# A change to a kernel

A Trainium2 kernel in raw Bass. Each change is traced through the code before it is run; then its result is given, and at the end why.

## The inputs

From the reference program:

~~~python
kernel_name = 'mk_seq_postln_d2_jaxref_r8_69c835'
~~~

The reference program's inputs, by name, type and shape:

~~~text
L0_attn_x: float32 [8, 256, 256]
L0_attn_W_Q: float32 [16, 128, 256]
L0_attn_W_K: float32 [16, 128, 256]
L0_attn_W_V: float32 [16, 128, 256]
L0_attn_W_O: float32 [16, 256, 128]
L0_ffn_gate_w: float32 [256, 32]
L0_ffn_wg: float32 [32, 256, 96]
L0_ffn_wu: float32 [32, 256, 96]
L0_ffn_wd: float32 [32, 96, 256]
L0_ffn_sg: float32 [256, 192]
L0_ffn_su: float32 [256, 192]
L0_ffn_sd: float32 [192, 256]
L1_attn_in_proj_w: float32 [1160, 256]
L1_attn_conv_w: float32 [640, 4]
L1_attn_conv_b: float32 [640]
L1_attn_dt_bias: float32 [8]
L1_attn_A_log: float32 [8]
L1_attn_D: float32 [8]
L1_attn_norm_w: float32 [512]
L1_attn_out_proj_w: float32 [256, 512]
L1_ffn_gate_w: float32 [16, 256]
L1_ffn_expert_up_w: float32 [16, 352, 256]
L1_ffn_expert_down_w: float32 [16, 256, 176]
L1_ffn_shared_up_w: float32 [704, 256]
L1_ffn_shared_down_w: float32 [256, 352]
~~~

## The kernel

This version passes the check below. Parts that the changes do not touch are left out, as marked.

~~~python
from collections import namedtuple
from contextlib import ExitStack
import concourse.bass as bass
from concourse import mybir
F32 = mybir.dt.float32
F32R = mybir.dt.float32r
I32 = mybir.dt.int32
ALU = mybir.AluOpType
ACT = mybir.ActivationFunctionType
AX = mybir.AxisListType
P = 128
BATCH, SEQ, D = 8, 256, 256
T = BATCH * SEQ
TILES = T // P
DC = D // P
BANK = 512
LN_EPS = 1e-5
QUAD = 4
QUADS = TILES // QUAD
HEADS, DH = 16, 128
HG = 2
GROUPS = HEADS // HG
PAIRS = BATCH // 2
UNITS = PAIRS * HG * 2
# ... lines 25 to 30 stand in the diff
OUT = -1e30
SENTINEL = -2e30
TAKEN = -3e30
L0 = dict(layer=0, experts=32, width=96, shared=192, top=6, rows=32, reuse=3)
L1 = dict(layer=1, experts=16, width=176, shared=352, top=4, groups=4, top_groups=2, rows=16, reuse=11)
LAYERS = L0, L1
for _l in LAYERS:
    _l["lead"] = -(-_l["shared"] // P)
    _l["tiles"] = _l["lead"] + _l["experts"] * _l["width"] // P
    _l["combs"] = _l["experts"] * _l["rows"] // P
E, NH, HP, NS, TAPS = 512, 8, 64, 64, 4
EJ = E // P
CJ = EJ + 1
PT = 2 * SEQ
SSM_EPS = 1e-6
ROW = 3 * P
TOP_BYTES = 32512
IN_JOBS = 10
PART = 256
IN_ITEM = L0["tiles"]
L1_ITEM = IN_ITEM + -(-IN_JOBS // 3)
SPLITS = 8
ITEMS = SPLITS * (GROUPS - 1)
assert L1_ITEM + L1["tiles"] <= ITEMS
LAG = 2
HALF = P // 2
ROUTED_QUADS = range(3)
def tiles_of(f, q):
    return f["lead"] if f is L1 and q in ROUTED_QUADS else f["tiles"]
STEP_LIST = [(f, q, j) for f in LAYERS for q in range(QUADS) for j in range(tiles_of(f, q))]
STEPS = len(STEP_LIST)
def step(s):
    return STEP_LIST[s]
def first_step(f, q):
    return STEP_LIST.index((f, q, 0))
def turn_no(f, q):
    return QUADS + q - len(ROUTED_QUADS) if f is L1 else q
def shared(s):
    f, _, j = step(s)
    return j < f["lead"]
def packed(s):
    f, _, j = step(s)
    return f["shared"] % P == HALF and j == f["shared"] // P
def ups(s):
    return sum(not packed(i) for i in range(s + 1))
def rows_of(s):
    return slice(HALF, P) if packed(s) else slice(0, P)
def combed(s):
    return sum(not shared(i) for i in range(s + 1))
def comb_blocks():
    for f in LAYERS:
        for q in range(QUADS):
            for m in range(f["combs"] if tiles_of(f, q) > f["lead"] else 0):
                s0 = first_step(f, q) + f["lead"] + m * f["reuse"]
                yield f, q, m, s0, s0 + f["reuse"] - 1
COMBS = list(comb_blocks())
def comb_block(s):
    f, q, j = step(s)
    return (QUADS * L0["combs"] if f is L1 else 0) + (q - (len(ROUTED_QUADS) if f is L1 else 0)) * f["combs"] + (j - f["lead"]) // f["reuse"]
def comb_landed(k):
    return sum(16 * (P // COMBS[i][0]["rows"]) for i in range(k % 2, k + 1, 2))
# ... lines 92 to 105 left out
LAST_ROWS = slice(HALF, HALF + REST)
# ... lines 107 to 153 left out
for _o, _i in sorted(ticks_of_slots(LAST_MARKS).items()):
    SLOTS_AT.setdefault(_i, []).append((PAIRS - 1, _o))
def slots_at(i):
    return [(p, o) for p, o in SLOTS_AT.get(i, ()) if NORM <= o < END]
def program(nc, x_rows, x_cols, attn_w, l0_gate, l1_gate, w_all, l1_w, ssm_cols, out_w, out):
    with ExitStack() as ctx:
        def sem(name):
            return ctx.enter_context(nc.semaphore(name))
        def dram(name, shape):
            return nc.dram_tensor(name, shape, F32, kind="Internal").ap()
        def hold(eng, semaphore, count):
            if not isinstance(count, int) or count > 0:
                eng.wait_ge(semaphore, count)
                eng.sem_inc(held, 1)
        held = sem("held")
        def wait(eng, semaphore, count):
            if not isinstance(count, int) or count > 0:
                eng.wait_ge(semaphore, count)
        class Region:
            def __init__(self, at):
                self.at = at
            def __call__(self, name, shape, dt=F32):
                size = 4
                for n in shape[1:]:
                    size *= n
                t = nc.alloc_sbuf_tensor_at(name, shape, dt, offset=self.at)
                self.at += -(-size // 64) * 64
                assert self.at <= nc.sbuf_usable_end, (name, self.at)
                return t
        keep = Region(nc.sbuf_base + 64 - nc.sbuf_base % 64)
        ident = keep("ident", [P, P])
        causal_at = keep.at
        causal = keep("causal", [P, 2 * P])
        x = keep("x", [P, TILES, D])
        xT_at = keep.at
        xT_hi = keep("xT_hi", [P, DC, T], F32R)
        xT_lo = keep("xT_lo", [P, DC, T], F32R)
        stats = keep("stats", [P, TILES, 6])
        mv = keep("mv", [P, TILES, 2])
        var, rstd, rtmp = (keep(n, [P, TILES]) for n in ("var", "rstd", "rtmp"))
        psum = ctx.enter_context(nc.psum_tensor("psum", [P, 8, BANK], F32))
        x_loaded = sem("x_loaded")
        const_ready = sem("const_ready")
        ZEROS, TABLES, SENTINELS = 5, 12, 15
        r = Region(keep.at)
        xT_raw = r("xT_raw", [P, DC, T])
        aw_raw = r("aw_raw", [P, WA])
        aw_hi = r("aw_hi", [P, WA], F32R)
        aw_lo = r("aw_lo", [P, WA], F32R)
        qT_first, kT_first = (r(n, [P, 2, HG, 2, P]) for n in ("qT_first", "kT_first"))
        qT_hi, qT_lo = (r(n, [P, 2, HG, 2, P], F32R) for n in ("qT_hi", "qT_lo"))
        kT_hi, kT_lo = (r(n, [P, 2, HG, 2 * SEQ], F32R) for n in ("kT_hi", "kT_lo"))
        v_hi, v_lo = (r(n, [P, 2, 2, HG * DH], F32R) for n in ("v_hi", "v_lo"))
        v_second = r("v_second", [P, 2, 2, HG * DH])
        s_sb = r("s_sb", [P, 2, 3 * P])
        p_sb = r("p_sb", [P, 3, 3 * P])
        pT_hi, pT_lo = (r(n, [P, 2, 2 * P], F32R) for n in ("pT_hi", "pT_lo"))
        pT_last = r("pT_last", [P, 2, P])
        zT_hi, zT_lo = (r(n, [P, 2, SEQ], F32R) for n in ("zT_hi", "zT_lo"))
        neg_max, row_sum, row_inv = (r(n, [P, 3, 2]) for n in ("neg_max", "row_sum", "row_inv"))
# ... lines 214 to 219 stand in the diff
        p_ready, r_ready, p_scaled = sem("p_ready"), sem("r_ready"), sem("p_scaled")
        pT_ready, pT_hi_ready, pT_lo_ready = sem("pT_ready"), sem("pT_hi_ready"), sem("pT_lo_ready")
# ... lines 222 to 227 stand in the diff
            lag_t, lag_v, lag_o = 2, 3, 4
            for i in range(UNITS + lag_o):
                jobs = []
                bp = i // (2 * HG)
                if i < UNITS - 2 * HG:
                    jobs = [(bp + 1, j) for j in ((0, 1), (2,), (3, 4), (5,))[i % 4]]
                elif UNITS - 3 <= i < UNITS - 3 + JOBS and next_group:
                    jobs = [(PAIRS, i - (UNITS - 3))]
                yield i, jobs[:1], jobs[1:], i if i < UNITS else None, *(i - g if 0 <= i - g < UNITS else None for g in (lag_t, lag_v, lag_o))
        def token_tile(bank, i):
            return bank.rearrange("p (b i t) -> p b i t", b=2, i=2)[:, :, i, :]
        def unit(u):
            return u // (2 * HG), u % (2 * HG) // 2, u % 2
        top_at = (nc.sbuf_usable_end - TOP_BYTES) // 64 * 64
        assert r.at <= top_at
        low = Region(keep.at)
        gated, act_sb = low("gated", [P, 2, BANK]), low("act_sb", [P, 2, BANK])
        act_hi, act_lo = low("act_hi", [P, 2, BANK], F32R), low("act_lo", [P, 2, BANK], F32R)
        over = Region(keep.at)
        xb = over("xb", [P, XB_RING, D])
        xbT = over("xbT", [P, 2, DC, BLOCK])
        b_act, b_gated = over("b_act", [P, 2, 2 * BLOCK]), over("b_gated", [P, 2, 2 * BLOCK])
        assert over.at <= low.at
        assert 2 * DC == BW_RING == UNITS_IN and max(BW, 2 * D) <= REGION
        bw = nc.alloc_sbuf_tensor_at("bw", [P, BW_RING, T], F32, offset=xT_at)
        assert OUT_RING == BW_RING and BW <= 2 * BANK
        b_outs = nc.alloc_sbuf_tensor_at("b_out", [P, OUT_RING, T], F32, offset=xT_at)
        b_out = b_outs[:, :, 2 * BANK:2 * BANK + D]
        og = nc.alloc_sbuf_tensor_at("og", [P, UNITS_IN, T], F32, offset=xT_at)
        stage = Region(top_at)
        raw_stage = stage("raw_stage", [P, 2, 3 * PART])
        split_stage = stage("split_stage", [P, 2, 3, 2, PART], F32R)
        high = Region(top_at)
        GU_RING, D_RING = 3, 3
        gu_w = high("gu_w", [P, GU_RING, 2, 2, PART], F32R)
        d_w = high("d_w", [P, D_RING, 2, PART], F32R)
        high.at = max(high.at, stage.at)
        zeros = nc.alloc_sbuf_tensor_at("zeros", [P, 1, BANK], F32, offset=high.at)
        comb = high("comb", [P, 2, BANK])
        gate_w = [{n: high(f"l{i}_gate_{n}", [P, DC * f["experts"]], dt) for n, dt in (("raw", F32), ("hi", F32R), ("lo", F32R))}
                  for i, f in enumerate(LAYERS)]
        logit, score, weight, comb_tok = (high(n, [P, QUAD, 32]) for n in ("logit", "score", "weight", "comb_tok"))
        choices = [high(f"l{i}_choice", [P, QUAD, f["experts"] + 8]) for i, f in enumerate(LAYERS)]
        chosen = high("chosen", [P, QUAD, SEL])
        top8, group_top8 = high("top8", [P, QUAD, 8]), high("group_top8", [P, QUAD, 8])
        group_choice, group_chosen = high("group_choice", [P, QUAD, 16]), high("group_chosen", [P, QUAD, 16])
        row_stat = high("row_stat", [P, QUAD])
        combT, logitT = high("combT", [32, BANK]), high("logitT", [32, BANK])
        small = Region(causal_at)
        cols = small("cols", [P, CJ * (TAPS + 1) + 2 * EJ + 2])
        ones_col, a_col = small("ones_col", [P, 1]), small("a_col", [P, 1])
        dt_tok = small("dt_tok", [P, 4, NH])
        mean_sq, rms, rms_tmp = (small(n, [P, 4]) for n in ("mean_sq", "rms", "rms_tmp"))
        IN_RING, DECAY_RING, MIXES = 3, 2, 4
        in_w = low("in_w", [P, IN_RING, 2, PART], F32R)
        square, square_sum = low("square", [P, PT]), low("square_sum", [P, PT])
        ow_hi, ow_lo = low("ow_hi", [P, EJ, D], F32R), low("ow_lo", [P, EJ, D], F32R)
        ow_raw = low("ow_raw", [P, EJ, D])
        start_row = low("start_row", [P, 2, 3, P])
        conv = low("conv", [P, CJ, PT])
# ... lines 288 to 299 left out
        ones, before = tables("ones", [P, P]), tables("before", [P, P])
# ... lines 301 to 376 left out
        def per_row(t):
            return t.rearrange("p (i a) -> p i a", a=1)
        def norm_banks(n, q):
            if n == 0:
                return C_BANK, D_BANK
            if n == 1:
                return A_BANK, B_BANK
            return (C_BANK if q >= ROUTED_QUADS[-1] else D_BANK), D_BANK
        def gu_bank(n):
            return GU_BANK + n % 2
        def up_w(n, c, i):
            a, b = PIECES[i]
            return bw[:, n % BW_RING, c * UP + a:c * UP + b]
        def down_w(n, i):
            return bw_last[0:HALF + REST, n % BW_RING, :] if i else bw[:, n % BW_RING, DC * UP:BW]
        def unit_rows(u):
            return u // (TOP // 2), (2 * (u % (TOP // 2)), 2 * (u % (TOP // 2)) + 1)
        def gate_banks(layer):
            return (D_BANK, D_BANK, D_BANK) if layer else (C_BANK, D_BANK, C_BANK)
        def proj_bank(k):
            if k >= JOB_G:
                return (A_BANK, B_BANK)[(k - JOB_G) % 2]
            return (A_BANK, B_BANK)[k % 2]
        def hT_bank(t):
            return (A_BANK, B_BANK)[t % 2]
        def in_job(k):
            return IN_ITEM + k // 3, k % 3
        def blocks_stored(eng):
            pairs = -(-BLOCKS // 2)
            for i in range(2):
                eng.wait_ge(b_stored[i], 16 * len(range(i, pairs, 2)))
        block = ctx.enter_context(nc.Block())
        @block.sync
        def _(sp):
            def raw_load(n, k):
                src = w_all[n] if isinstance(n, int) else w_all[bass.ds(n, 1)].rearrange("a p w -> p (a w)")
                sp.dma_start(raw_stage[:, k % 2, :], src).then_inc(raw_loaded[k % 2], 16)
            def split_store(n, k):
                dst = w_split[n] if isinstance(n, int) else w_split[bass.ds(n, 1)].rearrange("a p w -> p (a w)")
                sp.wait_ge(split_lo, n + 1)
                sp.dma_start(dst, split_stage[:, k % 2].rearrange("p j s w -> p (j s w)").bitcast(F32)).then_inc(split_stored[k % 2], 16)
            def zero(n):
                by_part = xs.rearrange("(n p r) d -> n p (r d)", p=P, r=ZERO_ROWS // P)
                dst = by_part[n] if isinstance(n, int) else by_part[bass.ds(n, 1)].rearrange("a p w -> p (a w)")
                sp.dma_start(dst.rearrange("p (a w) -> p a w", w=BANK), zeros[:].to_broadcast([P, ZERO_ROWS // P * D // BANK, BANK])) \
                    .then_inc(xs_zeroed, 16)
            def splits(g):
                for k in range(SPLITS):
                    if k < ZEROED:
                        zero(ZEROED * g + k)
                    n = SPLITS * g + k
                    split_store(n, k)
                    if not isinstance(g, int) or n + 2 < ITEMS:
                        raw_load(n + 2, k)
                    if k == 1:
                        sp.wait_ge(aw_split, 4 * (g + 1))
                        if isinstance(g, int):
                            sp.dma_start(aw_raw[:], attn_w[g + 1]).then_inc(aw_loaded, 16)
                        else:
                            sp.dma_start(aw_raw[:], attn_w[bass.ds(g + 1, 1)].rearrange("a p n -> p (a n)")).then_inc(aw_loaded, 16)
            for q in range(PAIRS):
# ... lines 438 to 444 stand in the diff
            for k in range(2):
                raw_load(k, k)
            sp.wait_ge(const_ready, ZEROS)
            splits(0)
            with sp.Fori(1, GROUPS - 2) as g:
                splits(g)
            splits(GROUPS - 2)
            for k in range(2):
                sp.wait_ge(split_stored[k], 16 * (ITEMS // 2))
            def item(s):
                f, _, j = step(s)
                return (L1_ITEM if f["layer"] else 0) + j
            def parts(n, a, b):
                return w_split[n].rearrange("p (j w) -> p j w", j=3)[:, a:b]
            def gu_load(s):
                if s >= GU_RING:
                    if packed(s - GU_RING):
                        sp.wait_ge(g_ready, s - GU_RING + 1)
                    else:
                        sp.wait_ge(u_ready, ups(s - GU_RING))
                sp.dma_start(gu_w[:, s % GU_RING].rearrange("p j s w -> p j (s w)").bitcast(F32), parts(item(s), 0, 2)).then_inc(gu_loaded[s % GU_RING], 16)
            def d_load(s):
                if s >= D_RING:
                    sp.wait_ge(down_done, s - D_RING + 1)
                sp.dma_start(d_w[:, s % D_RING].rearrange("p s w -> p (s w)").bitcast(F32), parts(item(s), 2, 3).rearrange("p j w -> p (j w)")) \
                    .then_inc(d_loaded[s % D_RING], 16)
            def comb_store(f, q):
                sp.wait_ge(combT_copied, turn_no(f, q) + 1)
                sp.dma_start(comb_dram[f["layer"]][:, q * BANK:(q + 1) * BANK], combT[0:f["experts"], :]).then_inc(comb_stored, 16)
            def comb_load(k):
                f, q, m, _, _ = COMBS[k]
                n = f["rows"]
                if k >= 2:
                    sp.wait_ge(comb_done, combed(COMBS[k - 2][4]))
                sp.wait_ge(comb_stored, 16 * (turn_no(f, q) + 1))
                for e in range(P // n):
                    src = comb_dram[f["layer"]][m * (P // n) + e, q * BANK:(q + 1) * BANK]
                    sp.dma_start(comb[e * n:(e + 1) * n, k % 2, :], src.partition_broadcast(n)).then_inc(comb_loaded[k % 2], 16)
            def in_load(p, k):
                n = IN_JOBS * p + k
                if n >= IN_RING:
                    sp.wait_ge(proj_ready, n - IN_RING + 1)
                a, part = in_job(k)
                sp.dma_start(in_w[:, n % IN_RING].rearrange("p s w -> p (s w)").bitcast(F32), parts(a, part, part + 1).rearrange("p j w -> p (j w)")) \
                    .then_inc(in_loaded[n % IN_RING], 16)
            def later_move(p):
                sp.wait_ge(conv_ready, CJ * p + 1)
                sp.dma_start(later[:], conv[NS:2 * NS, EJ, :]).then_inc(later_moved, 16)
            def rows_store(p):
                sp.wait_ge(rows_ready, p + 1)
                sp.dma_start(decay_dram[p], rows[:].rearrange("h b c -> h (b c)")).then_inc(rows_stored, 16)
            def decay_load(p, hd):
                g = p * NH + hd
                if hd == 0:
                    sp.wait_ge(rows_stored, 16 * p + 16)
                if g >= DECAY_RING:
                    sp.wait_ge(since_ready, g - DECAY_RING + 1)
                sp.dma_start(decay_all[:, g % DECAY_RING, :], decay_dram[p, hd ^ 1].partition_broadcast(P)).then_inc(decay_loaded[g % DECAY_RING], 16)
            def store(q):
                sp.wait_ge(ln_done[3], q + 1)
                sp.dma_start(out.rearrange("(i p) d -> p i d", p=P)[:, QUAD * q:QUAD * (q + 1), :], x[:, QUAD * q:QUAD * (q + 1), :]).then_inc(stored, 16)
            rows_of = {}
            def first_row_of(n):
                key = n // 8
                if key not in rows_of:
# ... lines 510 to 513 left out
                    _, rows_of[key] = nc.values_load_multi_w_load_instructions(
# ... lines 515 to 543 left out
            for i, t in enumerate(TICKS):
# ... lines 545 to 578 left out
                for k, (f, _, m, s0, _) in enumerate(COMBS):
# ... lines 580 to 593 left out
        def _(pool):
            pool.memset(ident[:], 0.0).then_inc(const_ready, 1)
            pool.memset(causal[:], 0.0).then_inc(const_ready, 1)
            pool.wait_ge(const_ready, 2)
            pool.affine_select(out=ident[:], in_=ident[:], compare_op=ALU.not_equal, fill=1.0, base=0,
                               pattern=[[-1, P]], channel_multiplier=1).then_inc(const_ready, 1)
            pool.affine_select(out=causal[:, P:2 * P], in_=causal[:, P:2 * P], compare_op=ALU.is_ge, fill=MASKED,
                               base=0, pattern=[[-1, P]], channel_multiplier=1).then_inc(const_ready, 1)
            pool.memset(zeros[:], 0.0).then_inc(const_ready, 1)
            def low_part(g, part):
                pool.wait_ge(aw_hi_done, 4 * g + part + 1)
                w = slice(part * WK, (part + 1) * WK)
                pool.tensor_tensor(aw_lo[:, w], aw_raw[:, w], aw_hi[:, w].bitcast(F32), ALU.subtract).then_inc(aw_split, 1)
# ... lines 607 to 621 left out
            for part in range(3):
                low_part(0, part)
            pool.memset(bw_last[0:HALF], 0.0).then_inc(const_ready, 1)
            pool.memset(prefix[:], 0.0).then_inc(const_ready, 1)
            pool.memset(ones[:], 1.0).then_inc(const_ready, 1)
            pool.wait_ge(const_ready, TABLES - 4)
            pool.affine_select(out=before[:], in_=ones[:], compare_op=ALU.is_gt, fill=0.0, base=0,
                               pattern=[[1, P]], channel_multiplier=-1).then_inc(const_ready, 1)
            pool.iota(region_start[:], pattern=[[REGION, SLOT]], base=1, channel_multiplier=0,
                      allow_small_or_imprecise_dtypes=True).then_inc(const_ready, 1)
            pool.iota(block_no[:], pattern=[[0, 1]], base=0, channel_multiplier=1, allow_small_or_imprecise_dtypes=True).then_inc(const_ready, 1)
            pool.iota(block_row[:], pattern=[[0, 1]], base=0, channel_multiplier=BLOCK, allow_small_or_imprecise_dtypes=True).then_inc(const_ready, 1)
# ... lines 634 to 637 left out
            for i in range(2):
                pool.memset(choices[i][:], SENTINEL).then_inc(const_ready, 1)
            pool.memset(group_choice[:], SENTINEL).then_inc(const_ready, 1)
# ... lines 641 to 647 left out
                pool.wait_ge(comb_loaded[comb_block(s) % 2], comb_landed(comb_block(s)))
                pool.tensor_tensor(act_sb[:, s % 2, :], act_sb[:, s % 2, :], comb[:, comb_block(s) % 2, :], ALU.mult).then_inc(comb_done, 1)
            def ssm_constants():
                pool.wait_ge(o_added, LAST_OUT)
                for b in range(2):
                    pool.memset(start_row[:, b, 1, :], 0.0)
                    for i in (0, 2):
                        pool.tensor_copy(start_row[:, b, i, :], ident[:])
                pool.memset(ones_col[:], 1.0).then_inc(start_ready, 1)
            def out_low():
                pool.wait_ge(ow_hi_done, 1)
                pool.tensor_tensor(ow_lo[:], ow_raw[:], ow_hi[:].bitcast(F32), ALU.subtract).then_inc(ow_split, 1)
            def mixes(p, hd):
                g = NH * p + hd
                pool.wait_ge(since_ready, g + 1)
                pool.wait_ge(gram_copied, 2 * p + 2)
                pool.tensor_tensor(mix[:, g % MIXES], mix[:, g % MIXES], gram[:], ALU.mult).then_inc(mix_ready, 1)
            def square_add(p, j):
                pool.wait_ge(square_ready, EJ * p + j + 1)
                pool.tensor_tensor(square_sum[:], square_sum[:], square[:], ALU.add).then_inc(square_added, 1)
            def scatter(q, v):
                if q == 0 and v == 0:
                    pool.wait_ge(xs_zeroed, 16 * ZEROED * (GROUPS - 1))
                if v == 0:
                    pool.wait_ge(placed, q + 1)
                tile, k = QUAD * q + v // TOP, v % TOP
                pool.indirect_dma_start(xs, bass.IndirectOffsetOnAxis(ap=row_of[:, tile, k:k + 1], axis=0), x[:, tile, :], None) \
                    .then_inc(scattered[q], 16)
            def gather(u):
                if u == 0:
                    blocks_stored(pool)
                    pool.wait_ge(weighed, len(ROUTED_QUADS))
                wait(pool, combined, u - UNITS_IN + 1)
                tile, ks = unit_rows(u)
                for j, k in enumerate(ks):
                    pool.indirect_dma_start(og[:, u % UNITS_IN, j * D:(j + 1) * D], None, os, bass.IndirectOffsetOnAxis(ap=back_of[:, tile, k:k + 1], axis=0)) \
                        .then_inc(og_loaded[u % UNITS_IN], 16)
            for i, t in enumerate(TICKS):
                if t.gate is not None and t.gate < BREAK and not shared(t.gate):
                    combine(t.gate)
                for q in ROUTED_QUADS:
                    for v in range(QUAD_ROWS):
                        if i == SCATTERED[q][v]:
                            scatter(q, v)
                if t.gate == 4:
                    ssm_constants()
                if t.gate == 9:
                    out_low()
                for p, o in slots_at(i):
                    for hd in range(NH):
                        if o == 13 + 2 * hd:
                            mixes(p, hd)
                    for j in range(1, EJ):
                        if o == 20 + 4 * j:
                            square_add(p, j)
            for u in range(UNITS_OUT):
                gather(u)
        @block.scalar
        def _(act):
            def tokens_high(q):
                act.wait_ge(tokens_loaded[q], 16)
# ... lines 709 to 716 stand in the diff
                act.wait_ge(raw_loaded[k % 2], 16 * ((SPLITS // 2) * g + k // 2 + 1))
                wait(act, split_stored[k % 2], 16 * ((SPLITS // 2) * g + k // 2))
                act.activation(split_stage[:, k % 2, :, 0, :], raw_stage[:, k % 2, :].rearrange("p (j w) -> p j w", j=3), ACT.Copy).then_inc(split_hi, 1)
            def qkv_high(g, bp, j):
                n = g * (PAIRS * JOBS) + bp * JOBS + j
                act.wait_ge(qkv_ready, n + 1)
                bank = psum[:, QKV_BANK + j % 2, :]
                if j >= 2 * HG:
                    act.activation(v_hi[:, bp % 2, j - 2 * HG, :], bank[:, 0:HG * DH], ACT.Copy).then_inc(qkv_hi, 1)
                elif j % 2:
                    act.activation(kT_first[:, bp % 2, j // 2], token_tile(bank, 0), ACT.Copy)
                    act.activation(kT_hi[:, bp % 2, j // 2, :], bank, ACT.Copy).then_inc(qkv_hi, 1)
                else:
                    act.activation(qT_hi[:, bp % 2, j // 2], token_tile(bank, 1), ACT.Copy).then_inc(qkv_hi, 1)
            def ln_high(n, q, c):
                act.wait_ge(lnT_ready[n], 2 * q + c + 1)
                act.activation(xT_hi[:, c, q * BANK:(q + 1) * BANK], psum[:, norm_banks(n, q)[c], :], ACT.Copy).then_inc(lnT_hi[n], 1)
            def gate_logits_copy(f, q):
                gi, e = QUADS * f["layer"] + q, f["experts"]
                act.wait_ge(logitT_ready, gi + 1)
                wait(act, logits_ready, gi)
                act.activation(logitT[0:e, :], psum[0:e, gate_banks(f["layer"])[0], :], ACT.Copy).then_inc(logitT_copied, 1)
            def gate_score(f, q):
                gi, e = QUADS * f["layer"] + q, f["experts"]
                wait(act, comb_ready, gi)
                if f["top"] == 6:
                    act.wait_ge(logits_ready, gi + 1)
                    logits = psum[:, gate_banks(f["layer"])[1], 0:QUAD * e].rearrange("p (i e) -> p i e", e=e)
                    act.activation(score[:, :, 0:e], logits, ACT.Sigmoid).then_inc(score_ready, 1)
                else:
                    act.wait_ge(shifted, q + 1)
                    act.activation(score[:, :, 0:e], weight[:, :, 0:e], ACT.Exp).then_inc(score_ready, 1)
            def group(g, next_group, split, norm):
                for i, jobs, more_jobs, u_s, u_t, u_v, u_o in attn_schedule(next_group):
                    if i == 2:
                        wait(act, o_ready, g * (2 * PAIRS))
                        high_part(g, 3)
                    if 10 <= i < 13 and next_group:
                        act.wait_ge(qkv_ready, (g + 1) * (PAIRS * JOBS) - (3, 2, 0)[i - 10])
                        high_part(g + 1, i - 10)
                    if u_s is not None:
                        u = u_s
                        act.wait_ge(s_masked, g * UNITS + u + 1)
                        if u >= 3:
                            act.wait_ge(pT_ready, g * UNITS + u - 2)
                        act.activation(p_sb[:, u % 3, 0:P], s_sb[:, u % 2, 0:P], ACT.Exp, bias=neg_max[:, u % 3, 0:1], scale=-1.0,
                                       accum_out=row_sum[:, u % 3, 0:1])
                        act.activation(p_sb[:, u % 3, P:3 * P], s_sb[:, u % 2, P:3 * P], ACT.Exp, bias=neg_max[:, u % 3, 1:2], scale=-1.0,
                                       accum_out=row_sum[:, u % 3, 1:2]).then_inc(p_ready, 1)
                    for bp, j in jobs:
                        qkv_high(g, bp, j)
                    if u_t is not None:
                        u = u_t
                        act.wait_ge(pT_ready, g * UNITS + u + 1)
                        act.activation(pT_last[:, u % 2, :], psum[:, PT_BANK, 2 * P:3 * P], ACT.Copy)
                        act.activation(pT_hi[:, u % 2, :], psum[:, PT_BANK, 0:2 * P], ACT.Copy).then_inc(pT_hi_ready, 1)
                    if u_v is not None:
                        u = u_v
                        act.wait_ge(z_ready, g * UNITS + u + 1)
                        act.activation(zT_hi[:, u % 2, :], psum[:, Z_BANK, 0:SEQ], ACT.Copy).then_inc(z_hi_ready, 1)
# ... lines 777 to 788 left out
            for part in range(3):
                high_part(0, part)
# ... lines 791 to 935 left out
        def _(dve):
# ... lines 937 to 941 left out
            def inverse_root(root, value, tmp):
                chained(dve.tensor_scalar(root.bitcast(I32), value.bitcast(I32), 1, None, ALU.logical_shift_right))
                chained(dve.tensor_scalar(root.bitcast(I32), root.bitcast(I32), -1, 0x5f3759df, ALU.mult, ALU.add))
                for _ in range(3):
# ... lines 946 to 952 left out
            def qkv_low(g, bp, j):
# ... lines 954 to 959 left out
                elif j % 2:
# ... lines 961 to 974 left out
            def ln_root(q):
                i = slice(QUAD * q, QUAD * (q + 1))
# ... lines 977 to 982 left out
            def ln_low(n, q, c):
                t = slice(q * BANK, (q + 1) * BANK)
                dve.wait_ge(lnT_hi[n], 2 * q + c + 1)
                dve.tensor_tensor(xT_lo[:, c, t], psum[:, norm_banks(n, q)[c], :], xT_hi[:, c, t].bitcast(F32), ALU.subtract).then_inc(lnT_lo[n], 1)
            def gate_read(f, q):
# ... lines 988 to 990 left out
                dve.wait_ge(const_ready, SENTINELS)
# ... lines 992 to 1016 left out
            def gate_choose(f, q):
# ... lines 1018 to 1031 left out
                if f is L1 and q in ROUTED_QUADS:
                    tiles, to = slice(QUAD * q, QUAD * (q + 1)), share[:, QUAD * q:QUAD * (q + 1), :]
# ... lines 1034 to 1055 left out
            def group(g, next_group, norm):
                for i, jobs, more_jobs, u_s, u_t, u_v, u_o in attn_schedule(next_group):
                    if u_s is not None:
# ... lines 1059 to 1062 left out
                        dve.tensor_tensor_reduce(s_sb[:, u % 2, 0:P], psum[:, S_BANK + u % 2, 0:P], causal[:, P:2 * P], -SCALE, 3e38,
                                                 ALU.add, ALU.min, neg_max[:, u % 3, 0:1])
                        dve.tensor_tensor_reduce(s_sb[:, u % 2, P:3 * P], psum[:, S_BANK + u % 2, P:3 * P], causal[:], -SCALE, 3e38,
# ... lines 1066 to 1088 left out
                    if u_o is not None and unit(u_o)[1] == HG - 1:
                        bp, _, b = unit(u_o)
# ... lines 1091 to 1113 left out
            dve.wait_ge(const_ready, 4)
# ... lines 1115 to 1119 left out
            def rows_placed(q):
                tiles = slice(QUAD * q, QUAD * (q + 1))
# ... lines 1122 to 1146 left out
            def rows_back(q):
                tiles = slice(QUAD * q, QUAD * (q + 1))
# ... lines 1149 to 1155 left out
            def weights_of(q):
                tiles = slice(QUAD * q, QUAD * (q + 1))
# ... lines 1158 to 1202 left out
            def add_down(s):
                f, q, _ = step(s)
# ... lines 1205 to 1400 left out
        def _(pe):
            def qkv_job(g, bp, j):
                n = g * (PAIRS * JOBS) + bp * JOBS + j
                if not isinstance(n, int) or n >= 2:
# ... lines 1405 to 1411 left out
                if j < 2 * HG:
                    w0 = (WK if j % 2 else WQ) + j // 2 * DC * DH
                    pairs = []
                    for c in range(DC):
                        w = slice(w0 + c * DH, w0 + (c + 1) * DH)
                        m = slice(bp * BANK, (bp + 1) * BANK)
                        pairs += passes(aw_hi[:, w], aw_lo[:, w], xT_hi[:, c, m], xT_lo[:, c, m])
                    chain(bank, pairs).then_inc(qkv_ready, 1)
                else:
                    for i in range(2):
                        t0 = bp * BANK + (2 * (j - 2 * HG) + i) * P
                        pairs = []
                        for c in range(DC):
                            w = slice(WV + c * HG * DH, WV + (c + 1) * HG * DH)
# ... lines 1426 to 1428 left out
            def scores(g, u):
# ... lines 1430 to 1432 left out
                pe.matmul(psum[:, S_BANK + u % 2, 0:P], qT_first[:, bp % 2, h, b, :], kT_first[:, bp % 2, h, b, :], start=True, stop=True)
                m = slice(b * SEQ, (b + 1) * SEQ)
                chain(psum[:, S_BANK + u % 2, P:3 * P], passes(
                    *(t[:, bp % 2, h, b, :] for t in (qT_hi, qT_lo)), *(t[:, bp % 2, h, m] for t in (kT_hi, kT_lo)))).then_inc(s_ready, 1)
            def transposes(g, u):
                pe.wait_ge(p_scaled, g * UNITS + u + 1)
                wait(pe, pT_lo_ready, g * UNITS + u)
                for i in range(3):
                    last = pe.transpose(psum[:, PT_BANK, i * P:(i + 1) * P], p_sb[:, u % 3, i * P:(i + 1) * P], ident[:])
                last.then_inc(pT_ready, 1)
            def values(g, u):
# ... lines 1444 to 1447 left out
                d = slice(h * DH, (h + 1) * DH)
# ... lines 1449 to 1452 left out
            def output(g, u):
# ... lines 1454 to 1459 left out
                w = slice(WO + h * D, WO + (h + 1) * D)
# ... lines 1461 to 1466 left out
            def ln_turn(n, q, c):
                bank = norm_banks(n, q)[c]
                pe.wait_ge(ln_done[n], q + 1)
                for k in range(QUAD):
                    last = pe.transpose(psum[:, bank, k * P:(k + 1) * P], x[:, QUAD * q + k, c * P:(c + 1) * P], ident[:])
                last.then_inc(lnT_ready[n], 1)
            def gate_logits(f, q):
                e, hi, lo = f["experts"], gate_w[f["layer"]]["hi"], gate_w[f["layer"]]["lo"]
                pe.wait_ge(gate_split, 2)
                pe.wait_ge(lnT_lo[2 * f["layer"]], DC * (q + 1))
                pairs = []
                for c in range(DC):
                    t, w = slice(q * BANK, (q + 1) * BANK), slice(c * e, (c + 1) * e)
                    pairs += passes(hi[:, w], lo[:, w], xT_hi[:, c, t], xT_lo[:, c, t])
                chain(psum[0:e, gate_banks(f["layer"])[0], :], pairs).then_inc(logitT_ready, 1)
            def gate_logits_turn(f, q):
                gi, e = QUADS * f["layer"] + q, f["experts"]
                pe.wait_ge(logitT_copied, gi + 1)
                for k in range(QUAD):
                    last = pe.transpose(psum[:, gate_banks(f["layer"])[1], k * e:(k + 1) * e], logitT[0:e, k * P:(k + 1) * P], ident[0:e, 0:e])
                last.then_inc(logits_ready, 1)
            def rank(q):
                pe.wait_ge(const_ready, TABLES)
                pe.wait_ge(mask_ready, q + 1)
                to = psum[:, D_BANK, RANK_AT:RANK_AT + QUAD * SLOT].rearrange("p (i e) -> p i e", e=SLOT)
                u = slice(QUAD * q, QUAD * (q + 1))
                chain(to, ((ones[:], prefix[:, u, :]), (before[:], mask[:, u, :]))).then_inc(rank_ready, 1)
            def count():
                pe.matmul(psum[:, D_BANK, COUNT_AT:COUNT_AT + SLOT], ones[:], prefix[:, ROUTED_TILES, :], start=True, stop=True) \
                    .then_inc(rank_ready, 1)
            def rows_turn():
                pe.wait_ge(placed, SUMS)
                pe.transpose(psum[0:1, D_BANK, ROWS_AT:ROWS_AT + P], first_row[:], ident[:]).then_inc(rank_ready, 1)
            def gate_turn(f, q):
                gi, e = QUADS * f["layer"] + q, f["experts"]
                pe.wait_ge(comb_ready, gi + 1)
                for k in range(QUAD):
                    last = pe.transpose(psum[0:e, gate_banks(f["layer"])[2], k * P:(k + 1) * P], comb_tok[:, k, 0:e], ident[:])
                last.then_inc(combT_ready, 1)
            def group(g, next_group, norm):
                for i, jobs, more_jobs, u_s, u_t, u_v, u_o in attn_schedule(next_group):
                    if u_s is not None:
                        scores(g, u_s)
                    for bp, j in jobs:
                        qkv_job(g, bp, j)
                    if u_t is not None:
                        transposes(g, u_t)
                    if u_v is not None:
                        values(g, u_v)
                    for bp, j in more_jobs:
                        qkv_job(g, bp, j)
                    if u_o is not None:
                        output(g, u_o)
                    if norm and i == 13:
                        pe.wait_ge(qkv_lo, GROUPS * PAIRS * JOBS)
                        for c in range(DC):
                            ln_turn(0, 0, c)
                    if norm and i == 15:
                        gate_logits(L0, 0)
                    if norm and i == 16:
# ... lines 1527 to 1532 stand in the diff
            group(0, True, False)
            with pe.Fori(1, GROUPS - 1) as g:
                group(g, True, False)
            group(GROUPS - 1, False, True)
            def gate_up(s):
                f, q, j = step(s)
                pe.wait_ge(gu_loaded[s % GU_RING], 16 * (s // GU_RING) + 16)
                if j == 0:
                    pe.wait_ge(lnT_lo[2 * f["layer"]], DC * (q + 1))
                if s == 0:
                    pe.wait_ge(s_masked, LAST_UNIT)
                wait(pe, gated_ready, s)
                if s and packed(s - 1):
                    pe.wait_ge(t_ready, s)
                for i, bank, ready in ((0, G_BANK, g_ready), (1, U_BANK, u_ready))[:1 if packed(s) else 2]:
                    if i:
                        wait(pe, t_ready, s)
                    pairs = []
                    for c in range(DC):
                        w, t = slice(c * P, (c + 1) * P), slice(q * BANK, (q + 1) * BANK)
                        pairs += passes(gu_w[:, s % GU_RING, i, 0, w], gu_w[:, s % GU_RING, i, 1, w], xT_hi[:, c, t], xT_lo[:, c, t])
                    chain(psum[:, bank, :], pairs).then_inc(ready, 1)
            def down(s):
                f, q, j = step(s)
                last_tile = j == f["tiles"] - 1
                pe.wait_ge(d_loaded[s % D_RING], 16 * (s // D_RING) + 16)
                if j == 0:
                    wait(pe, y_added, 2 * (QUADS * f["layer"] + q))
                r = rows_of(s)
                w_hi, w_lo = (d_w[r, s % D_RING, i, :] for i in range(2))
                pe.wait_ge(act_hi_ready, s + 1)
                for k in range(QUAD):
                    t, to = slice(k * P, (k + 1) * P), psum[:, Y_BANK + k // 2, k % 2 * D:(k % 2 + 1) * D]
                    a = act_hi[r, s % 2, t]
                    chain(to, ((a, w_hi), (a, w_lo)), start=j == 0 and k % 2 == 0, stop=False, skip_group_check=True)
                pe.wait_ge(act_lo_ready, s + 1)
                for k in range(QUAD):
                    t, to = slice(k * P, (k + 1) * P), psum[:, Y_BANK + k // 2, k % 2 * D:(k % 2 + 1) * D]
                    last = chain(to, ((act_lo[r, s % 2, t], w_hi),), start=False, stop=last_tile, skip_group_check=True)
                last.then_inc(down_done, 1)
            def project(p, k):
                n, part = IN_JOBS * p + k, slice(p * PT, (p + 1) * PT)
                pe.wait_ge(in_loaded[n % IN_RING], 16 * (n // IN_RING) + 16)
                pairs = []
                for c in range(DC):
                    w = slice(c * P, (c + 1) * P)
                    pairs += passes(in_w[:, n % IN_RING, 0, w], in_w[:, n % IN_RING, 1, w], xT_hi[:, c, part], xT_lo[:, c, part])
                chain(psum[:, proj_bank(k), :], pairs).then_inc(proj_ready, 1)
            def turn_steps(p):
                pe.wait_ge(dt_ready, p + 1)
                for i in range(4):
                    last = pe.transpose(psum[:, C_BANK, i * NH:(i + 1) * NH], dt[:, i * P:(i + 1) * P], ident[0:NH, 0:NH])
                last.then_inc(dtT_ready, 1)
            def keys_rows(p, b):
                pe.wait_ge(conv_ready, CJ * p + 1)
                pe.wait_ge(later_moved, 16 * p + 16)
                if b == 0:
                    pe.wait_ge(dt_tok_ready, p + 1)
                else:
                    pe.wait_ge(gram_copied, 2 * p + 1)
# ... lines 1593 to 1596 left out
            def turns(p, t):
# ... lines 1598 to 1602 left out
                for j in range(EJ):
                    last = pe.transpose(psum[:, hT_bank(t), j * P:(j + 1) * P], conv[:, j, t * P:(t + 1) * P], ident[:])
                last.then_inc(hT_ready, 1)
            def products(p, hd):
# ... lines 1607 to 1612 left out
                for b in range(2):
                    n = HP if hd % 2 else 2 * HP
                    c = slice(hd // 2 * 2 * HP, hd // 2 * 2 * HP + n)
# ... lines 1616 to 1627 left out
            def project_out(p, b):
# ... lines 1629 to 1633 left out
                for i in range(2):
                    s = slice((2 * b + i) * P, (2 * b + i + 1) * P)
# ... lines 1636 to 1640 left out
            def block_turn(n):
                pe.wait_ge(tokens_loaded[n % XB_RING], 16 * (n // XB_RING) + 32)
                wait(pe, xbT_ready, n)
                for c in range(DC):
                    last = pe.transpose(psum[:, TURN_BANK, c * BLOCK:(c + 1) * BLOCK], xb[:, n % XB_RING, c * P:(c + 1) * P], ident[:])
# ... lines 1646 to 1658 left out
            for i, t in enumerate(TICKS):
# ... lines 1660 to 1695 left out
                for p, o in slots_at(i):
# ... lines 1697 to 1738 left out
                    if o == 34:
# ... lines 1740 to 1742 left out
                        elif p < PAIRS - 1:
# ... lines 1744 to 1768 left out
def lay_out(inputs):
# ... lines 1770 to 1777 left out
    attn_w = np.concatenate([q, k, v, o], axis=2)
# ... lines 1779 to 1833 left out
    out = dict(x_rows=x, x_cols=x.T, attn_w=attn_w, l0_gate=rows(a["L0_ffn_gate_w"]), l1_gate=rows(a["L1_ffn_gate_w"].T),
# ... lines 1835 to 1846 left out
~~~

## The check

Each version is built for the chip and then run in the instruction-level simulator with its race detector on. The run must end, and the outputs must be finite and agree with the reference within bounds. A version can fail by a data race, a semaphore race, a deadlock, NaN or inf, wrong values, a read of memory that it has not written, or a refusal by the build. The simulator fills memory that was never written with NaN and refuses most reads of bytes that still belong to an earlier tile.

## Change 1, to the kernel above

~~~diff
--- before.py
+++ after.py
@@ -25,6 +25,7 @@
 JOBS = 2 * HG + 2
 WQ, WK, WV, WO = 0, HG * DC * DH, 2 * HG * DC * DH, 3 * HG * DC * DH
 WA = 3 * HG * DC * DH + HG * D
+AW_PARTS = WA // WK
 MASKED = -1e9 * DH ** 0.5
 SCALE = DH ** -0.5
 SEL = 40
@@ -214,6 +215,7 @@
         tokens_loaded = [sem(f"tokens_loaded{i}") for i in range(PAIRS)]
         xT_hi_ready, xT_lo_ready = sem("xT_hi_ready"), sem("xT_lo_ready")
         aw_loaded, aw_split = sem("aw_loaded"), sem("aw_split")
+        aw_first = [sem(f"aw_first{i}") for i in range(AW_PARTS)]
         aw_hi_done = sem("aw_hi_done")
         qkv_ready, qkv_hi, qkv_lo = sem("qkv_ready"), sem("qkv_hi"), sem("qkv_lo")
         s_ready, s_masked = sem("s_ready"), sem("s_masked")
@@ -222,6 +224,7 @@
         z_ready, z_hi_ready, z_lo_ready = sem("z_ready"), sem("z_hi_ready"), sem("z_lo_ready")
         o_ready, o_added = sem("o_ready"), sem("o_added")
         S_BANK, PT_BANK, Z_BANK, O_BANK, QKV_BANK = 0, 2, 3, 4, 6
+        WARM = 24
         def passes(a_hi, a_lo, b_hi, b_lo):
             return ((a_hi, b_hi), (a_hi, b_lo), (a_lo, b_hi))
         def attn_schedule(next_group):
@@ -438,7 +441,9 @@
                 sp.dma_start(xT_raw[:, :, q * BANK:(q + 1) * BANK],
                              x_cols.rearrange("(c p) t -> p c t", p=P)[:, :, q * BANK:(q + 1) * BANK]).then_inc(tokens_loaded[q], 16)
                 if q == 0:
-                    sp.dma_start(aw_raw[:], attn_w[0]).then_inc(aw_loaded, 16)
+                    for part in range(AW_PARTS):
+                        w = slice(part * WK, (part + 1) * WK)
+                        sp.dma_start(aw_raw[:, w], attn_w[0][:, w]).then_inc(aw_first[part], 16)
             sp.dma_start(x[:], x_rows.rearrange("(i p) d -> p i d", p=P)).then_inc(x_loaded, 16)
             for i, g in enumerate((l0_gate, l1_gate)):
                 sp.dma_start(gate_w[i]["raw"][:], g.rearrange("p c e -> p (c e)")).then_inc(gate_loaded, 16)
@@ -709,8 +714,10 @@
                 act.activation(xT_hi[:, :, q * BANK:(q + 1) * BANK], xT_raw[:, :, q * BANK:(q + 1) * BANK],
                                ACT.Copy).then_inc(xT_hi_ready, 1)
             def high_part(g, part):
-                if part == 0:
-                    act.wait_ge(aw_loaded, 16 * g + 16)
+                if isinstance(g, int) and g == 0:
+                    act.wait_ge(aw_first[part], 16)
+                elif part == 0:
+                    act.wait_ge(aw_loaded, 16 * g)
                 w = slice(part * WK, (part + 1) * WK)
                 act.activation(aw_hi[:, w], aw_raw[:, w], ACT.Copy).then_inc(aw_hi_done, 1)
             def split_high(g, k):
@@ -1527,6 +1534,9 @@
                         gate_logits_turn(L0, 0)
                     if norm and i == 19:
                         gate_turn(L0, 0)
+            pe.wait_ge(const_ready, 3)
+            for _ in range(WARM):
+                pe.transpose(psum[:, S_BANK, 0:P], ident[:], ident[:])
             for j in range(JOBS):
                 qkv_job(0, 0, j)
             pe.wait_ge(const_ready, 4)
~~~

### Trace

1. The diff, hunk by hunk.
 - Constants: `AW_PARTS = WA // WK`.
 - Semaphores: a new list `aw_first`, one per part.
 - Constants beside the bank numbers: `WARM = 24`.
 - Sync queue, `q == 0`: the single load of `aw_raw` from `attn_w[0]` on `aw_loaded` becomes one load per part, on `aw_first[part]`.
 - Scalar, `high_part`: group 0 waits on `aw_first[part]`; other groups wait, at part 0 only, for `aw_loaded` at `16 * g`.
 - PE, ahead of the first `qkv_job`: a wait on `const_ready` at 3, then 24 transposes of `ident` into `psum[:, S_BANK, 0:P]`.

2. Sizes. HG = 2, DC = 2, DH = 128, D = 256. WK = 512, WV = 1024, WO = 1536, and WA = 3*512 + 2*256 = 2048. So AW_PARTS = 4 with no remainder. The slices are 0:512, 512:1024, 1024:1536 and 1536:2048. Together they cover `aw_raw` exactly and do not overlap. Each load moves 128 rows of 2 KiB from `attn_w[0][:, w]` into the same shape, F32 to F32. Nothing casts, so the sync queue may issue it. The last dimension is contiguous and the descriptor count is tiny.

3. Does each first wait mean the data landed? The Trainium skill's DMA page says only the full 16 on a semaphore shows that all the data of a DMA has landed, and warns against two in-flight DMAs sharing one. Here each of the four loads has its own semaphore, incremented once, and each is awaited at 16. Four loads on a shared `aw_loaded` would have been ambiguous; these are not.

4. Group 0 on the scalar queue. `for part in range(3): high_part(0, part)` waits on `aw_first[0..2]` in turn, each before its own read of `aw_raw[:, w]`. Part 3 comes in `group`, at `i == 2`: `high_part(g, 3)`. With g the int 0 it takes the first branch and waits `aw_first[3]` at 16. Could g be a register on that trip? Then `isinstance(g, int)` is false, part 3 has no wait, and columns 1536:2048 would be read unguarded. The scalar queue's calls of `group` are among the lines left out. The printed calls on the PE are `group(0, True, False)`, `pe.Fori(1, GROUPS - 1)` and `group(GROUPS - 1, False, True)`, and the sync queue peels `splits(0)` likewise. The printed lines give no register trip for group 0, so the question remains only as a small uncertainty.

5. Count of `aw_loaded` in later groups. GROUPS = 8. In `splits(g)` at k == 1 the sync queue loads `attn_w[g + 1]` for g = 0 to 6, with one increment of 16 each. After g = 0 the value is 16; after g = 3 it is 64; after g = 6 it is 112. The scalar queue calls `high_part(g + 1, i - 10)` at i = 10, 11, 12.
 - First: g = 0 gives an argument of int 1. It is an int but not 0, so part 0 waits 16*1 = 16.
 - Middle: loop value 3 gives the register expression 4, and the wait is 64.
 - Last: argument 7, wait 112.
 All three equal the value after the matching load. The removal of the group-0 increment and of the `+ 16` agree, so no wait is unreachable. Parts 1, 2 and the later part 3 follow the part-0 wait on the same sequencer, and those loads are single DMAs of the whole buffer.

6. Overwrite of `aw_raw`. Before loading group g + 1, the sync queue executes `sp.wait_ge(aw_split, 4 * (g + 1))`. For g = 0 that is 4: all four low parts have finished. `low_part` for part p waits `aw_hi_done` at 4*0 + p + 1, which comes after the scalar copy, which comes after `aw_first[p]` reached 16. So each of the four loads is ordered ahead of the next load through this chain. Pool's reads of `aw_raw` in parts 0 to 2 ride on the same chain; the call for part 3 is left out, but its body is printed. Does the group-1 load create a circular wait? The scalar copy of part 3 of group 0 itself waits only on `aw_first[3]`, already issued near the start of the sync queue, ahead of `splits(0)`. No cycle forms through that wait.

7. Warm transposes, input. Pool increments `const_ready` with the memset of `ident` (1), the memset of `causal` (2), then `affine_select` on `ident` (3), on `causal` (4), and `zeros` (5). Can the value 3 appear with `ident` unfinished? The two memsets are both counted by `pool.wait_ge(const_ready, 2)`, so 3 needs one of Pool's instructions behind that wait: a select or the memset of `zeros`. The skill's GPSIMD page says completion needs all eight cores, and that each core starts instruction N+1 only after its own share of N. Neither the causal select nor the memset of `zeros` can therefore complete ahead of the ident select, and 3 denotes finished `ident`. Counting on with the tables: ones makes 8 = TABLES - 4, the select and three iotas make 12 = TABLES. The printed increments all belong to Pool, so no other engine muddies the count.

8. Warm transposes, legality and output. Both operands are F32 `[P, P]` in SBUF, and the output is F32 `[P, 128]`, 512 bytes of bank 0. The same form occurs in `transposes` and `ln_turn`. The 24 writes overlap one another, and `scores(0, 0)` later writes the same columns with `start=True`. The skill's PSUM page states that matmuls start and complete in program order and PSUM writes land in issue order, so these overlapping writes, all with 128 rows on one row tile, are ordered. Do the leftover bits matter? `start=True` clears the bank's bits and overwrites, so the identity values never enter a score.

9. Could another engine touch bank 0 during the warm loop? In attention, bank 0 is read by DVE for even units, and those results are announced by `s_ready`, raised only by `scores`, later on the PE queue. The `qkv_job` calls use banks 6 and 7. No bank conflict arises. The added wait at 3 depends only on Pool's opening instructions, which wait for nothing from the PE, and the later wait at 4 is still present.

10. Resources. No SBUF or PSUM allocation is added. Four more semaphores are taken; the full total cannot be formed from the printed lines, and the skill gives 256 per core, of which some are reserved.

11. Weighing. The warm loop and the renumbered `aw_loaded` both close on printed lines. The riskiest new access is the scalar read of part 3 in group 0, closed by `act.wait_ge(aw_first[part], 16)` as long as that group is traced with an int. The remaining doubts are that peeling and the semaphore budget. The forecast is a pass.

Verdict before the run: it passes the check (chance of passing: 88 in 100).

### Result

The version passed the check. It also gave the right result on a Trainium2 chip.

## Why change 1 passed

A near version failed with a semaphore race:

~~~text
SemaphoreRace: Activation (I-3835) waits for semaphore $109 aw_loaded >= 16, which can be met by SP (I-172) (incremented it to 16) and also by SP (I-175) (incremented it to 64): on hardware the wait may pass after either.
~~~

From that version to this one:

~~~diff
--- before.py
+++ after.py
@@ -216,4 +216,5 @@
         xT_hi_ready, xT_lo_ready = sem("xT_hi_ready"), sem("xT_lo_ready")
         aw_loaded, aw_split = sem("aw_loaded"), sem("aw_split")
+        aw_first = [sem(f"aw_first{i}") for i in range(AW_PARTS)]
         aw_hi_done = sem("aw_hi_done")
         qkv_ready, qkv_hi, qkv_lo = sem("qkv_ready"), sem("qkv_hi"), sem("qkv_lo")
@@ -443,5 +444,5 @@
                     for part in range(AW_PARTS):
                         w = slice(part * WK, (part + 1) * WK)
-                        sp.dma_start(aw_raw[:, w], attn_w[0][:, w]).then_inc(aw_loaded, 16)
+                        sp.dma_start(aw_raw[:, w], attn_w[0][:, w]).then_inc(aw_first[part], 16)
             sp.dma_start(x[:], x_rows.rearrange("(i p) d -> p i d", p=P)).then_inc(x_loaded, 16)
             for i, g in enumerate((l0_gate, l1_gate)):
@@ -715,7 +716,7 @@
             def high_part(g, part):
                 if isinstance(g, int) and g == 0:
-                    act.wait_ge(aw_loaded, 16 * (part + 1))
+                    act.wait_ge(aw_first[part], 16)
                 elif part == 0:
-                    act.wait_ge(aw_loaded, 16 * g + 16 * AW_PARTS)
+                    act.wait_ge(aw_loaded, 16 * g)
                 w = slice(part * WK, (part + 1) * WK)
                 act.activation(aw_hi[:, w], aw_raw[:, w], ACT.Copy).then_inc(aw_hi_done, 1)
~~~

The easiest place to break was the cut of the one load of `attn_w[0]` into four. With HG = 2, DC = 2 and DH = 128, `WK` is 512 and `WA` is 2048, so `AW_PARTS` is 4 and the slices cover `aw_raw` exactly. Each load increments its own `aw_first[part]`, and `act.wait_ge(aw_first[part], 16)` stands before the copy that reads that slice. Only that slice's load can meet the wait.

The near version put all four loads on `aw_loaded` and waited for `16 * (part + 1)`. The message says the wait for 16 can be met by SP (I-172), which brought the count to 16, and by SP (I-175), which brought it to 64. No wait stands between these loads, so their increments can mix on `aw_loaded`. The DMA page of the Trainium skill supports this: completion is not FIFO per issuing engine, and increments from two DMAs in flight on one semaphore can add up to a threshold before either has landed. The wait could then pass with slice 0 still missing.

The later groups stay exact. `aw_loaded` no longer counts group 0, so group g waits for `16 * g`. The next load is issued only after `sp.wait_ge(aw_split, 4 * (g + 1))`, which needs all four low parts, so those loads never overlap in flight.

The trace in hindsight. The forecast was right. Step 3 decided it: one semaphore per load, awaited at 16, where a shared `aw_loaded` would be ambiguous, which is the near version's fault. Steps 5 and 6 close the later counts, recounted as 16, 64 and 112. Step 4 rested on the left-out calls of the scalar queue's `group`, and step 10 on a semaphore total that cannot be formed. The pass shows that the build accepts the semaphores and that no race arises from part 3 of group 0.

To carry over. When one DMA is cut into several that are in flight together, check that no wait for one piece can be met before that piece's full increment, and that later thresholds on the old semaphore drop the increments that moved away.
